# A change to a kernel

A Trainium2 kernel in raw Bass. Each change is traced through the code before it is run; then its result is given, and at the end why.

## The inputs

From the reference program:

~~~python
kernel_name = 'mk_cond_resid_d2_seqx_r2_10ffca'
_drawn_inputs = setup_inputs
def setup_inputs(seed: int=0):
    np.random.seed(seed)
    _w = jnp.asarray
    def _rec_inputs():
        import jax
        import jax.numpy as jnp
        _rk = jax.random.key(seed)
        x = -7.109e-05 + 0.9999 * jax.random.normal(jax.random.fold_in(_rk, 1), (8, 1024, 512), jnp.float32)
        _lenS = 1024 - jax.random.randint(jax.random.fold_in(_rk, 7), (8,), 0, max(1, 1024 // 4) + 1, jnp.int32)
        _lenS2 = 1024 - jax.random.randint(jax.random.fold_in(_rk, 8), (8,), 0, max(1, 1024 // 4) + 1, jnp.int32)
        cond_1024 = -0.00356592 + 0.997978 * jax.random.normal(jax.random.fold_in(_rk, 11), (8, 512), jnp.float32)
        return (x, cond_1024)
    x, cond_1024 = _rec_inputs()
    def _L0_cond_setup():
        import jax, jax.numpy as jnp
        import numpy as np
        import math
        N, T, D, H = (128, 256, 512, 512)
        key = jax.random.key(seed)
        k1, k2, k3, k4 = jax.random.split(key, 4)
        x = jax.random.normal(k1, (N, T, D), dtype=jnp.float32)
        h0 = jax.random.normal(k2, (N, H), dtype=jnp.float32)
        Wx = jax.random.normal(k3, (D, H), dtype=jnp.float32) / math.sqrt(D)
        Wh = jax.random.normal(k4, (H, H), dtype=jnp.float32) / math.sqrt(H)
        b = jnp.zeros((H,), dtype=jnp.float32)
        return {'x': x, 'h0': h0, 'Wx': Wx, 'Wh': Wh, 'b': b}
    _L0_cond_all = _L0_cond_setup()
    _L0_cond_in = {k: v for k, v in _L0_cond_all.items() if k in ('Wx', 'Wh', 'b')}
    del _L0_cond_all
    def _L1_cond_setup():
        import jax, jax.numpy as jnp
        import numpy as np
        N, T, D, H = (128, 256, 512, 512)
        key = jax.random.key(seed)
        k1, k2, k3, k4 = jax.random.split(key, 4)
        x = jax.random.normal(k1, (N, T, D), dtype=jnp.float32)
        h0 = jax.random.normal(k2, (N, H), dtype=jnp.float32)
        Wx = jax.random.normal(k3, (D, H), dtype=jnp.float32) / np.sqrt(D)
        Wh = jax.random.normal(k4, (H, H), dtype=jnp.float32) / np.sqrt(H)
        b = jnp.zeros((H,), dtype=jnp.float32)
        return {'x': x, 'h0': h0, 'Wx': Wx, 'Wh': Wh, 'b': b}
    _L1_cond_all = _L1_cond_setup()
    _L1_cond_in = {k: v for k, v in _L1_cond_all.items() if k in ('Wx', 'Wh', 'b')}
    del _L1_cond_all
    return {'x': x, 'cond_1024': cond_1024, 'L0_cond_Wx': _L0_cond_in['Wx'], 'L0_cond_Wh': _L0_cond_in['Wh'], 'L0_cond_b': _L0_cond_in['b'], 'L1_cond_Wx': _L1_cond_in['Wx'], 'L1_cond_Wh': _L1_cond_in['Wh'], 'L1_cond_b': _L1_cond_in['b']}
def setup_inputs(seed=0):
    import zlib
    import numpy as np
    out = dict(_drawn_inputs(seed))
    spreads = {'L0_cond_b': (0.0, 0.1), 'L1_cond_b': (0.0, 0.1)}
    factors = {}
    for name, (base, spread) in spreads.items():
        noise = np.random.default_rng([zlib.crc32(name.encode()), seed]).standard_normal(out[name].shape)
        drawn = base * np.exp(spread * noise) if base else spread * noise
        out[name] = jnp.asarray(drawn.astype(out[name].dtype))
    for name, factor in factors.items():
        out[name] = (out[name] * factor).astype(out[name].dtype)
    return out
~~~

## The kernel

This version passes the check below.

~~~python
from contextlib import ExitStack
import numpy as np
import concourse.bass as bass
from concourse import mybir
F32 = mybir.dt.float32
BF16 = mybir.dt.bfloat16
ALU = mybir.AluOpType
ACT = mybir.ActivationFunctionType
AX = mybir.AxisListType
P = 128
B, T, D = 8, 1024, 512
KC = D // P
KB = 2
PARTS = 3
QG = 4
S4 = 4
ROWS = S4 * B
COLS = KC * B
GRP = S4 * COLS
NG = T // S4
DMA = 16
RING = 8
HALF = 4 * (P + B)
LAG = RING
WARM = 8
FIRST = 2
AFTER = T // RING - 1
END = AFTER + 3
LAYERS = (0, 1)
def number(l, s):
    n = s - LAG * l
    return n if 0 <= n < T else None
ORDER = [(l, n) for s in range(T + LAG) for l in LAYERS if (n := number(l, s)) is not None]
STEP_AT = {step: i + 1 for i, step in enumerate(ORDER)}
PROJECT = (((0, 0), (0, 1)), ((0, 2), (1, 0)), ((1, 1), (1, 2)), ((1, 3), (0, 3)))
BLOCKS = ((0, 1, 2), (1, 0, 2), (2, 1, 3), (3, 1, 2))
LOWEST = (0, 0, 1, 1)
def build(nc, x, h_init, weights, out):
    ctx = ExitStack()
    with ctx:
        def sb(name, shape, dt=F32):
            return ctx.enter_context(nc.sbuf_tensor(name, shape, dt))
        def psum(name):
            return ctx.enter_context(nc.psum_tensor(name, [P, 512], F32))
        def sem(name):
            return ctx.enter_context(nc.semaphore(name))
        def upper(ap):
            return ap.bitcast(BF16).rearrange("p (n two) -> p n two", two=2)[:, :, 1]
        wx = [sb(f"wx{l}", [P, KC, D]) for l in LAYERS]
        wh = [sb(f"wh{l}", [P, KC, D]) for l in LAYERS]
        bias = [sb(f"bias{l}", [P, P]) for l in LAYERS]
        wh_rest = sb("wh_rest", [P, KB * D])
        wh_part = sb("wh_part", [P, PARTS, KB * D], BF16)
        zeros = sb("zeros", [P, P], BF16)
        ones = sb("ones", [P, P])
        mask = sb("mask", [P, P])
        h_first = sb("h_first", [P, COLS])
        h = [sb(f"h{l}", [P, 2 * HALF + B]) for l in LAYERS]
        z1 = [sb(f"z1_{i}", [P, COLS]) for i in range(2)]
        zt = [[sb(f"zt{l}_{i}", [P, P]) for i in range(2)] for l in LAYERS]
        x_pe, x_dve, x_mid, x_out = ([sb(f"{name}{j}", [P, GRP]) for j in range(2)]
                                     for name in ("x_pe", "x_dve", "x_mid", "x_out"))
        ps0 = [psum(f"ps0_{i}") for i in range(2)]
        ps_xw1 = [psum(f"ps_xw1_{i}") for i in range(2)]
        ps_rec1 = [psum(f"ps_rec1_{i}") for i in range(2)]
        s_wx0 = [sem(f"wx0_loaded{k}") for k in range(KC)]
        s_wx1 = sem("wx1_loaded")
        s_wh = [sem(f"wh_loaded{l}") for l in LAYERS]
        s_wrest = sem("wh_rest_made")
        s_wpart = sem("wh_part_made")
        s_bias = sem("bias_loaded")
        s_zeros = sem("zeros_made")
        s_ones = sem("ones_made")
        s_mask = sem("mask_made")
        s_marked = sem("banks_marked")
        s_clear = sem("cleared")
        s_first = sem("h_first_loaded")
        s_hinit = sem("h_first_placed")
        s_hrest = sem("h_first_rest")
        s_hsplit = sem("h_first_split")
        x_first = [sem(f"x_first{j}") for j in range(2)]
        s_seed = sem("first_banks_seeded")
        seed0_done = [sem(f"seed0_done{j}") for j in range(2)]
        seed1_done = sem("seed1_done")
        proj1_done = sem("proj1_done")
        zt1_done = sem("zt1_done")
        z1_done = sem("z1_done")
        rest_done = sem("rest_done")
        split_done = [sem(f"split_done{j}") for j in range(2)]
        rec_done = sem("rec_done")
        zt0_done = sem("zt0_done")
        x_used = sem("x_pe_used")
        mid_done = sem("mid_done")
        out_done = sem("out_done")
        h_last = sem("h_last")
        x_pe_loaded = [sem(f"x_pe_loaded{j}") for j in range(2)]
        x_dve_loaded = [sem(f"x_dve_loaded{j}") for j in range(2)]
        out_free = [sem(f"out_free{j}") for j in range(2)]
        h_done = [sem(f"h_done{j}") for j in range(2)]
        def h_count(l, n):
            s = n + LAG * l
            steps = [(m, t) for t in range(s - s % S4, s + 1) for m in LAYERS
                     if number(m, t) is not None and (m, number(m, t)) != (0, T - 1)]
            return h_done[s // S4 % 2], steps.index((l, s)) + 1
        def split_count(n):
            s = n + LAG
            return split_done[s // S4 % 2], s % S4 + 1
        block = ctx.enter_context(nc.Block())
        def window(n):
            w = n % RING
            return w // 4 * HALF + w % 4 * P + (32 if w % 4 == 3 else 0), B * ((n + 1) % 4)
        def h_step(l, n):
            at, _ = window(n)
            return h[l][:, at:at + P].rearrange("p (k r) -> p k r", r=ROWS)
        def h_of(l, n):
            off = window(n)[1]
            return h_step(l, n)[:, :, off:off + B]
        def h_group(l, c):
            at = c % 2 * HALF + B
            return h[l][:, at:at + HALF].rearrange("p (s z) -> p s z", s=S4)[:, :, 0:P].rearrange(
                "p s (k r) -> p s k r", r=ROWS)[:, :, :, 0:B]
        def h1_bits(n):
            at, _ = window(n)
            return h[1][:, at:at + P].bitcast(BF16).rearrange("p (k r two) -> p k r two", r=ROWS, two=2)[:, :, :, 1]
        def h1_cols(n, part):
            at = BLOCKS[(n + 1) % S4][part] * B
            return slice(at, at + B)
        def x_group(xs, c):
            return xs[c % 2][:, :].rearrange("p (k s b) -> p s k b", s=S4, b=B)
        @block.sync
        def _(sp):
            def load(xs, loaded, c):
                sp.dma_start(xs[c % 2][:, :], x[:, c, :]).then_inc(loaded[c % 2], DMA)
            sp.dma_start(x_pe[0][:, :], x[:, 0, :]).then_inc(x_first[0], DMA)
            for k in range(KC):
                sp.dma_start(wx[0][:, k, :], weights[0][0][:, k, :]).then_inc(s_wx0[k], DMA)
            sp.dma_start(x_pe[1][:, :], x[:, 1, :]).then_inc(x_first[1], DMA)
            load(x_dve, x_dve_loaded, 0)
            load(x_dve, x_dve_loaded, 1)
            sp.wait_ge(s_wh[0], DMA)
            sp.dma_start(wh[1][:, :, :], weights[1][1]).then_inc(s_wh[1], DMA)
            sp.dma_start(wx[1][:, :, :], weights[1][0]).then_inc(s_wx1, DMA)
            for c in range(1, NG + 4):
                if c >= 4:
                    sp.wait_ge(out_done, c - 3)
                    sp.dma_start(out[:, c - 4, :], x_out[c % 2][:, :]).then_inc(out_free[c % 2], DMA)
                if 2 <= c < NG:
                    sp.wait_ge(mid_done, c - 1)
                    load(x_dve, x_dve_loaded, c)
                if 2 <= c + 1 < NG:
                    sp.wait_ge(x_used, c)
                    load(x_pe, x_pe_loaded, c + 1)
            for e in out_free:
                sp.wait_ge(e, NG // 2 * DMA)
        @block.tensor
        def _(pe):
            def rows(bank, g):
                return bank[32 * g:32 * g + 32, 0:P]
            def project(l, c, k):
                src = (x_mid if l else x_pe)[c % 2][:, k * ROWS:(k + 1) * ROWS]
                bank = (ps_xw1 if l else ps0)[c % 2]
                for g in range(QG):
                    mm = pe.matmul(rows(bank, g), src, wx[l][:, k, g * P:(g + 1) * P], start=False, stop=False,
                                   skip_group_check=True, tile_position=(0, 32 * g))
                if k == KC - 1:
                    mm.then_inc(proj1_done if l else x_used, 1)
            def recur0(n):
                if n:
                    pe.wait_ge(*h_count(0, n - 1))
                for k in range(KC):
                    for g in range(QG):
                        mm = pe.matmul(rows(ps0[n // S4 % 2], g), h_step(0, n - 1)[:, k, :],
                                       wh[0][:, k, g * P:(g + 1) * P], start=False, stop=k == KC - 1,
                                       skip_group_check=True, tile_position=(0, 32 * g))
                mm.then_inc(rec_done, 1)
            def recur1(n):
                bank = ps_rec1[n % 2]
                if n:
                    pe.wait_ge(*h_count(1, n - 1))
                else:
                    pe.wait_ge(s_wh[1], DMA)
                    pe.wait_ge(seed1_done, 1)
                for k in range(KB, KC):
                    for g in range(QG):
                        pe.matmul(rows(bank, g), h_step(1, n - 1)[:, k, :], wh[1][:, k, g * P:(g + 1) * P],
                                  start=False, stop=False, skip_group_check=True, tile_position=(0, 32 * g))
                if n:
                    pe.wait_ge(*split_count(n - 1))
                else:
                    pe.wait_ge(s_hsplit, 1)
                    pe.wait_ge(s_wpart, PARTS)
                for k in range(KB):
                    for i in range(PARTS):
                        for g in range(QG):
                            at = k * D + g * P
                            mm = pe.matmul(rows(bank, g), h1_bits(n - 1)[:, k, :], wh_part[:, i, at:at + P],
                                           start=False, stop=k == KB - 1 and i == PARTS - 1, skip_group_check=True,
                                           tile_position=(0, 32 * g))
                mm.then_inc(rec_done, 1)
            def projection(s, half):
                l, k = PROJECT[s % S4][half]
                c = (s - 5) // S4 if l else s // S4 + 1
                if 0 <= c < NG:
                    if k == 0 and (l, c) == (0, 1):
                        pe.wait_ge(x_first[1], DMA)
                    if k == 0 and l == 0 and c >= 2:
                        pe.wait_ge(seed0_done[c % 2], 1)
                    if k == 0 and (l, c) == (1, 0):
                        pe.wait_ge(s_wx1, DMA)
                        pe.wait_ge(mid_done, 1)
                    project(l, c, k)
            def turn(r):
                for s in range(RING * r, RING * (r + 1)):
                    if (n := number(0, s)) is not None:
                        recur0(n)
                    projection(s, 0)
                    if (n := number(1, s)) is not None:
                        recur1(n)
                    projection(s, 1)
            pe.wait_ge(s_zeros, 1)
            for i in range(WARM):
                for bank in (*ps0, *ps_xw1, *ps_rec1):
                    for g in range(QG):
                        mm = pe.matmul(rows(bank, g), zeros[:, 0:ROWS], zeros[:, :], start=True, stop=False,
                                       skip_group_check=True, tile_position=(0, 32 * g))
            mm.then_inc(s_marked, 1)
            pe.wait_ge(x_first[0], DMA)
            pe.wait_ge(s_seed, 1)
            for k in range(KC):
                pe.wait_ge(s_wx0[k], DMA)
                project(0, 0, k)
            pe.wait_ge(s_wh[0], DMA)
            pe.wait_ge(s_hinit, 2)
            pe.wait_ge(s_seed, 4)
            for r in range(FIRST):
                turn(r)
            with pe.Fori(0, AFTER - FIRST, 1):
                turn(FIRST)
            for r in range(AFTER, END):
                turn(r)
        @block.scalar
        def _(act):
            def seed(l, c):
                return act.activation((ps_xw1 if l else ps0)[c % 2][:, 0:P], bias[l][:, :], ACT.Copy)
            def begin1(n):
                c, t = n // S4, n % S4
                if t == 0:
                    act.wait_ge(proj1_done, c + 1)
                act.activation(ps_rec1[n % 2][:, 0:P], ps_xw1[c % 2][:, 0:P], ACT.Copy,
                               scale=mask[:, 32 * t:32 * t + 1]).then_inc(seed1_done, 1)
            def tanh0(n):
                c = (n + 5) // S4
                if n % S4 == 3 and 2 <= c < NG:
                    act.wait_ge(x_pe_loaded[c % 2], DMA * (c // 2))
                act.wait_ge(zt0_done, n + 1)
                src = zt[0][n % 2][:, :].rearrange("p (k r) -> p k r", r=ROWS)
                off = B * (n % S4)
                act.activation(h_of(0, n), src[:, :, off:off + B], ACT.Tanh).then_inc(
                    h_last if n == T - 1 else h_count(0, n)[0], 1)
            def tanh1(n):
                if n % S4 == 0 and n // S4 + 1 < NG:
                    act.wait_ge(mid_done, n // S4 + 2)
                act.wait_ge(z1_done, n + 1)
                act.activation(h_of(1, n), z1[n % 2][:, :].rearrange("p (k b) -> p k b", k=KC), ACT.Tanh).then_inc(
                    h_count(1, n)[0], 1)
            def slot(s):
                last = None
                for l in LAYERS:
                    if (m := number(l, s - 1)) is not None and (l, m) != (0, T - 1):
                        last = (l, m)
                if (n := number(0, s)) is not None:
                    tanh0(n)
                    c = n // S4 + 2
                    if n % S4 == S4 - 1 and c < NG:
                        seed(0, c).then_inc(seed0_done[c % 2], 1)
                    c = (n + 3) // S4
                    if n % S4 == 1 and 2 <= c < NG:
                        act.sem_inc(seed0_done[c % 2], -1)
                if (n := number(1, s + 1)) is not None:
                    begin1(n)
                c = s // S4 - 1
                if s % S4 == 0 and 2 <= c < NG:
                    act.wait_ge(seed1_done, S4 * (c - 1))
                    seed(1, c)
                if (n := number(1, s)) is not None:
                    tanh1(n)
                if s % S4 == 0 and s:
                    done, count = h_count(*last)
                    act.sem_inc(done, -count)
            for l in LAYERS:
                act.dma_start(bias[l][:, :], weights[l][2]).then_inc(s_bias, DMA)
            act.dma_start(wh[0][:, :, :], weights[0][1]).then_inc(s_wh[0], DMA)
            act.wait_ge(s_marked, 1)
            act.wait_ge(s_bias, 2 * DMA)
            for l, c in ((0, 0), (0, 1), (1, 0), (1, 1)):
                seed(l, c).then_inc(s_seed, 1)
            act.wait_ge(s_mask, 1)
            for s in range(T + LAG):
                slot(s)
        @block.gpsimd
        def _(pool):
            pool.dma_start(h_first[:, :], h_init).then_inc(s_first, DMA)
            for l in LAYERS:
                pool.memset(h[l][:, :], 0.0).then_inc(s_clear, 1)
            pool.wait_ge(s_wh[1], DMA)
            full, rest = wh[1][:, 0:KB, :].rearrange("p k d -> p (k d)"), wh_rest[:, :]
            pool.tensor_tensor(rest, full, upper(full), ALU.subtract).then_inc(s_wrest, 1)
            pool.tensor_copy(wh_part[:, 0, :], upper(full)).then_inc(s_wpart, 1)
            pool.wait_ge(s_wrest, 1)
            pool.tensor_copy(wh_part[:, 1, :], upper(rest)).then_inc(s_wpart, 1)
            pool.tensor_tensor(wh_part[:, 2, :], rest, upper(rest), ALU.subtract).then_inc(s_wpart, 1)
        @block.vector
        def _(dve):
            def turn0(n):
                dve.wait_ge(rec_done, STEP_AT[0, n])
                dve.transpose(zt[0][n % 2][:, :], ps0[n // S4 % 2][:, 0:P]).then_inc(zt0_done, 1)
            def turn1(n):
                dve.wait_ge(rec_done, STEP_AT[1, n])
                dve.transpose(zt[1][n % 2][:, :], ps_rec1[n % 2][:, 0:P]).then_inc(zt1_done, 1)
            def total1(n):
                at = LOWEST[n % S4] * B
                dve.wait_ge(zt1_done, n + 1)
                dve.tensor_reduce(z1[n % 2][:, :].rearrange("p (k b) -> p k b", k=KC),
                                  zt[1][n % 2][:, :].rearrange("p (k r) -> p k r", r=ROWS)[
                                      :, :, at:at + PARTS * B].rearrange("p k (i b) -> p k b i", b=B),
                                  AX.X, ALU.add).then_inc(z1_done, 1)
            def rest(n, part):
                step, to, of = h_step(1, n), h1_cols(n, part), h1_cols(n, part - 1)
                return dve.tensor_tensor(step[:, 0:KB, to], step[:, 0:KB, of], h1_bits(n)[:, 0:KB, of], ALU.subtract)
            def split1(n):
                dve.wait_ge(*h_count(1, n))
                rest(n, 1).then_inc(rest_done, 1)
                dve.wait_ge(rest_done, n + 1)
                rest(n, 2).then_inc(split_count(n)[0], 1)
            def sum_mid(c):
                dve.wait_ge(x_dve_loaded[c % 2], DMA * (c // 2 + 1))
                if c >= 2:
                    dve.wait_ge(out_done, c - 1)
                if c == NG - 1:
                    dve.wait_ge(h_last, 1)
                dve.tensor_tensor(x_group(x_mid, c), x_group(x_dve, c), h_group(0, c), ALU.add).then_inc(mid_done, 1)
            def sum_out(c):
                if c >= 2:
                    dve.wait_ge(out_free[c % 2], DMA * (c // 2))
                dve.tensor_tensor(x_group(x_out, c), x_group(x_mid, c), h_group(1, c), ALU.add).then_inc(out_done, 1)
            def slot(s):
                if (n := number(0, s)) is not None:
                    turn0(n)
                if s % S4 == 0:
                    if 0 <= (c := s // S4 - 3) < NG:
                        sum_out(c)
                    if 0 <= (c := s // S4 - 1) < NG:
                        sum_mid(c)
                if (n := number(1, s)) is not None:
                    turn1(n)
                    if n % S4 == 0 and n:
                        done, count = split_count(n - 1)
                        dve.sem_inc(done, -count)
                    total1(n)
                    split1(n)
            dve.memset(zeros[:, :], 0.0).then_inc(s_zeros, 1)
            dve.memset(ones[:, :], 0.0).then_inc(s_ones, 1)
            dve.wait_ge(s_ones, 1)
            for t in range(S4):
                at = (ROWS + B) * t
                dve.memset(ones[:, at:at + B], 1.0).then_inc(s_ones, 1)
            dve.wait_ge(s_ones, 1 + S4)
            dve.transpose(mask[:, :], ones[:, :]).then_inc(s_mask, 1)
            dve.wait_ge(s_clear, 2)
            dve.wait_ge(s_first, DMA)
            for dst in (h_of(0, -1), h_of(1, -1)):
                dve.tensor_copy(dst, h_first[:, :].rearrange("p (k b) -> p k b", k=KC)).then_inc(s_hinit, 1)
            dve.wait_ge(s_hinit, 2)
            rest(-1, 1).then_inc(s_hrest, 1)
            dve.wait_ge(s_hrest, 1)
            rest(-1, 2).then_inc(s_hsplit, 1)
            for s in range(T + LAG + 1):
                slot(s)
def kernel(x, cond_1024, L0_cond_Wx, L0_cond_Wh, L0_cond_b, L1_cond_Wx, L1_cond_Wh, L1_cond_b):
    import concourse.bacc as bacc
    from concourse.bass_utils import run_bass_kernel_spmd
    packed = np.ascontiguousarray
    x, cond = np.asarray(x), np.asarray(cond_1024)
    arrays = {
        "x_t": packed(x.reshape(B, T // S4, S4, QG, KC, 32).transpose(3, 5, 1, 4, 2, 0).reshape(P, T // S4, GRP)),
        "cond_t": packed(cond.reshape(B, QG, KC, 32).transpose(1, 3, 2, 0).reshape(P, COLS)),
    }
    for l, (wx, wh, b) in enumerate(((L0_cond_Wx, L0_cond_Wh, L0_cond_b), (L1_cond_Wx, L1_cond_Wh, L1_cond_b))):
        for name, w in (("wx", wx), ("wh", wh)):
            arrays[f"{name}{l}_in"] = packed(
                np.asarray(w).reshape(QG, KC, 32, D).transpose(0, 2, 1, 3).reshape(P, KC, D))
        arrays[f"b{l}_in"] = packed(np.repeat(np.asarray(b).reshape(QG, P), 32, axis=0))
    nc = bacc.Bacc("TRN2", target_bir_lowering=False, num_devices=1)
    ap = {n: nc.dram_tensor(n, a.shape, mybir.dt.from_np(a.dtype), kind="ExternalInput").ap()
          for n, a in arrays.items()}
    out = nc.dram_tensor("out_t", (P, T // S4, GRP), F32, kind="ExternalOutput").ap()
    build(nc, ap["x_t"], ap["cond_t"], [(ap[f"wx{l}_in"], ap[f"wh{l}_in"], ap[f"b{l}_in"]) for l in (0, 1)], out)
    r = run_bass_kernel_spmd(nc, [arrays], core_ids=[0])
    got = np.asarray(r.results[0]["out_t"])
    return np.ascontiguousarray(
        got.reshape(QG, 32, T // S4, KC, S4, B).transpose(5, 2, 4, 0, 3, 1).reshape(B, T, D))
~~~

## The check

Each version is built for the chip and then run in the instruction-level simulator with its race detector on. The run must end, and the outputs must be finite and agree with the reference within bounds. A version can fail by a data race, a semaphore race, a deadlock, NaN or inf, wrong values, a read of memory that it has not written, or a refusal by the build. The simulator fills memory that was never written with NaN and refuses most reads of bytes that still belong to an earlier tile. The race detector takes semaphore waits and drains, with what follows from them, as order. Queue order serves between TensorE's matmuls and transposes, except in the row-tile case below; on another engine it does not order a compute instruction's write after an earlier compute instruction's read, whatever the distance. It also counts as data races, when nothing orders them, two engines on one PSUM bank and 32-partition quadrant, reads included; two matmuls from different row tiles of one tiling mode into one bank and quadrant; and two Pool instructions in which different Q7 cores both read or both write the same 16 partitions, the cores being counted from each operand's start partition. A wait on an engine's compute instruction covers its earlier compute instructions. Most reads of SBUF or PSUM bytes last written under another tensor's name are refused, padding included.

## Change 1, to the kernel above

~~~diff
--- before.py
+++ after.py
@@ -10,7 +10,7 @@
 P = 128
 B, T, D = 8, 1024, 512
 KC = D // P
-KB = 2
+KB = 3
 PARTS = 3
 QG = 4
 S4 = 4
@@ -30,7 +30,10 @@
 def number(l, s):
     n = s - LAG * l
     return n if 0 <= n < T else None
-ORDER = [(l, n) for s in range(T + LAG) for l in LAYERS if (n := number(l, s)) is not None]
+HALVES = (slice(2, 4), slice(0, 2))
+IN_PARTS = (slice(2, 3), slice(0, 2))
+ORDER = [(l, n, i) for s in range(T + LAG) for l in LAYERS if (n := number(l, s)) is not None
+         for i in range(1 + l)]
 STEP_AT = {step: i + 1 for i, step in enumerate(ORDER)}
 PROJECT = (((0, 0), (0, 1)), ((0, 2), (1, 0)), ((1, 1), (1, 2)), ((1, 3), (0, 3)))
 BLOCKS = ((0, 1, 2), (1, 0, 2), (2, 1, 3), (3, 1, 2))
@@ -97,14 +100,14 @@
         x_dve_loaded = [sem(f"x_dve_loaded{j}") for j in range(2)]
         out_free = [sem(f"out_free{j}") for j in range(2)]
         h_done = [sem(f"h_done{j}") for j in range(2)]
-        def h_count(l, n):
+        def h_count(l, n, i=0):
             s = n + LAG * l
-            steps = [(m, t) for t in range(s - s % S4, s + 1) for m in LAYERS
+            steps = [(m, t, j) for t in range(s - s % S4, s + 1) for m in LAYERS for j in range(1 + m)
                      if number(m, t) is not None and (m, number(m, t)) != (0, T - 1)]
-            return h_done[s // S4 % 2], steps.index((l, s)) + 1
-        def split_count(n):
+            return h_done[s // S4 % 2], steps.index((l, s, i)) + 1
+        def split_count(n, i):
             s = n + LAG
-            return split_done[s // S4 % 2], s % S4 + 1
+            return split_done[s // S4 % 2], 2 * (s % S4) + i + 1
         block = ctx.enter_context(nc.Block())
         def window(n):
             w = n % RING
@@ -173,30 +176,37 @@
                                        wh[0][:, k, g * P:(g + 1) * P], start=False, stop=k == KC - 1,
                                        skip_group_check=True, tile_position=(0, 32 * g))
                 mm.then_inc(rec_done, 1)
+            def in_parts(n, k, cols, stop):
+                for i in range(PARTS):
+                    for g in range(QG):
+                        at = k * D + g * P
+                        mm = pe.matmul(ps_rec1[n % 2][32 * g:32 * g + 32, cols], h1_bits(n - 1)[:, k, :],
+                                       wh_part[:, i, at + cols.start:at + cols.stop], start=False,
+                                       stop=stop and i == PARTS - 1, skip_group_check=True,
+                                       tile_position=(0, 32 * g))
+                return mm
             def recur1(n):
-                bank = ps_rec1[n % 2]
                 if n:
                     pe.wait_ge(*h_count(1, n - 1))
                 else:
                     pe.wait_ge(s_wh[1], DMA)
                     pe.wait_ge(seed1_done, 1)
-                for k in range(KB, KC):
-                    for g in range(QG):
-                        pe.matmul(rows(bank, g), h_step(1, n - 1)[:, k, :], wh[1][:, k, g * P:(g + 1) * P],
-                                  start=False, stop=False, skip_group_check=True, tile_position=(0, 32 * g))
+                for g in range(QG):
+                    pe.matmul(rows(ps_rec1[n % 2], g), h_step(1, n - 1)[:, KB, :],
+                              wh[1][:, KB, g * P:(g + 1) * P], start=False, stop=False, skip_group_check=True,
+                              tile_position=(0, 32 * g))
                 if n:
-                    pe.wait_ge(*split_count(n - 1))
+                    pe.wait_ge(*split_count(n - 1, 0))
                 else:
                     pe.wait_ge(s_hsplit, 1)
                     pe.wait_ge(s_wpart, PARTS)
-                for k in range(KB):
-                    for i in range(PARTS):
-                        for g in range(QG):
-                            at = k * D + g * P
-                            mm = pe.matmul(rows(bank, g), h1_bits(n - 1)[:, k, :], wh_part[:, i, at:at + P],
-                                           start=False, stop=k == KB - 1 and i == PARTS - 1, skip_group_check=True,
-                                           tile_position=(0, 32 * g))
-                mm.then_inc(rec_done, 1)
+                in_parts(n, 2, slice(0, P), False)
+                if n:
+                    pe.wait_ge(*split_count(n - 1, 1))
+                for half in HALVES:
+                    cols = slice(half.start * ROWS, half.stop * ROWS)
+                    in_parts(n, 0, cols, False)
+                    in_parts(n, 1, cols, True).then_inc(rec_done, 1)
             def projection(s, half):
                 l, k = PROJECT[s % S4][half]
                 c = (s - 5) // S4 if l else s // S4 + 1
@@ -260,14 +270,16 @@
             def tanh1(n):
                 if n % S4 == 0 and n // S4 + 1 < NG:
                     act.wait_ge(mid_done, n // S4 + 2)
-                act.wait_ge(z1_done, n + 1)
-                act.activation(h_of(1, n), z1[n % 2][:, :].rearrange("p (k b) -> p k b", k=KC), ACT.Tanh).then_inc(
-                    h_count(1, n)[0], 1)
+                for i, half in enumerate(HALVES):
+                    act.wait_ge(z1_done, 2 * n + i + 1)
+                    act.activation(h_of(1, n)[:, half, :],
+                                   z1[n % 2][:, :].rearrange("p (k b) -> p k b", k=KC)[:, half, :],
+                                   ACT.Tanh).then_inc(h_count(1, n, i)[0], 1)
             def slot(s):
                 last = None
                 for l in LAYERS:
                     if (m := number(l, s - 1)) is not None and (l, m) != (0, T - 1):
-                        last = (l, m)
+                        last = (l, m, l)
                 if (n := number(0, s)) is not None:
                     tanh0(n)
                     c = n // S4 + 2
@@ -299,6 +311,23 @@
                 slot(s)
         @block.gpsimd
         def _(pool):
+            def sum_mid(c):
+                pool.wait_ge(x_dve_loaded[c % 2], DMA * (c // 2 + 1))
+                if c >= 2:
+                    pool.wait_ge(out_done, c - 1)
+                if c == NG - 1:
+                    pool.wait_ge(h_last, 1)
+                else:
+                    pool.wait_ge(rec_done, STEP_AT[0, S4 * (c + 1), 0])
+                pool.tensor_tensor(x_group(x_mid, c), x_group(x_dve, c), h_group(0, c), ALU.add).then_inc(mid_done, 1)
+            def sum_out(c):
+                if c >= 2:
+                    pool.wait_ge(out_free[c % 2], DMA * (c // 2))
+                if c == NG - 1:
+                    pool.wait_ge(*h_count(1, T - 1, 1))
+                else:
+                    pool.wait_ge(rec_done, STEP_AT[1, S4 * (c + 1), 0])
+                pool.tensor_tensor(x_group(x_out, c), x_group(x_mid, c), h_group(1, c), ALU.add).then_inc(out_done, 1)
             pool.dma_start(h_first[:, :], h_init).then_inc(s_first, DMA)
             for l in LAYERS:
                 pool.memset(h[l][:, :], 0.0).then_inc(s_clear, 1)
@@ -306,55 +335,50 @@
             full, rest = wh[1][:, 0:KB, :].rearrange("p k d -> p (k d)"), wh_rest[:, :]
             pool.tensor_tensor(rest, full, upper(full), ALU.subtract).then_inc(s_wrest, 1)
             pool.tensor_copy(wh_part[:, 0, :], upper(full)).then_inc(s_wpart, 1)
+            sum_mid(0)
             pool.wait_ge(s_wrest, 1)
             pool.tensor_copy(wh_part[:, 1, :], upper(rest)).then_inc(s_wpart, 1)
             pool.tensor_tensor(wh_part[:, 2, :], rest, upper(rest), ALU.subtract).then_inc(s_wpart, 1)
+            for c in range(1, NG + 2):
+                if c >= 2:
+                    sum_out(c - 2)
+                if c < NG:
+                    sum_mid(c)
         @block.vector
         def _(dve):
             def turn0(n):
-                dve.wait_ge(rec_done, STEP_AT[0, n])
+                dve.wait_ge(rec_done, STEP_AT[0, n, 0])
                 dve.transpose(zt[0][n % 2][:, :], ps0[n // S4 % 2][:, 0:P]).then_inc(zt0_done, 1)
             def turn1(n):
-                dve.wait_ge(rec_done, STEP_AT[1, n])
-                dve.transpose(zt[1][n % 2][:, :], ps_rec1[n % 2][:, 0:P]).then_inc(zt1_done, 1)
+                for i, half in enumerate(HALVES):
+                    cols = slice(half.start * ROWS, half.stop * ROWS)
+                    dve.wait_ge(rec_done, STEP_AT[1, n, i])
+                    dve.transpose(zt[1][n % 2][:, cols], ps_rec1[n % 2][:, cols]).then_inc(zt1_done, 1)
             def total1(n):
                 at = LOWEST[n % S4] * B
-                dve.wait_ge(zt1_done, n + 1)
-                dve.tensor_reduce(z1[n % 2][:, :].rearrange("p (k b) -> p k b", k=KC),
-                                  zt[1][n % 2][:, :].rearrange("p (k r) -> p k r", r=ROWS)[
-                                      :, :, at:at + PARTS * B].rearrange("p k (i b) -> p k b i", b=B),
-                                  AX.X, ALU.add).then_inc(z1_done, 1)
-            def rest(n, part):
+                for i, half in enumerate(HALVES):
+                    dve.wait_ge(zt1_done, 2 * n + i + 1)
+                    dve.tensor_reduce(z1[n % 2][:, :].rearrange("p (k b) -> p k b", k=KC)[:, half, :],
+                                      zt[1][n % 2][:, :].rearrange("p (k r) -> p k r", r=ROWS)[
+                                          :, half, at:at + PARTS * B].rearrange("p k (i b) -> p k b i", b=B),
+                                      AX.X, ALU.add).then_inc(z1_done, 1)
+            def rest(n, part, tiles):
                 step, to, of = h_step(1, n), h1_cols(n, part), h1_cols(n, part - 1)
-                return dve.tensor_tensor(step[:, 0:KB, to], step[:, 0:KB, of], h1_bits(n)[:, 0:KB, of], ALU.subtract)
+                return dve.tensor_tensor(step[:, tiles, to], step[:, tiles, of], h1_bits(n)[:, tiles, of],
+                                         ALU.subtract)
             def split1(n):
-                dve.wait_ge(*h_count(1, n))
-                rest(n, 1).then_inc(rest_done, 1)
-                dve.wait_ge(rest_done, n + 1)
-                rest(n, 2).then_inc(split_count(n)[0], 1)
-            def sum_mid(c):
-                dve.wait_ge(x_dve_loaded[c % 2], DMA * (c // 2 + 1))
-                if c >= 2:
-                    dve.wait_ge(out_done, c - 1)
-                if c == NG - 1:
-                    dve.wait_ge(h_last, 1)
-                dve.tensor_tensor(x_group(x_mid, c), x_group(x_dve, c), h_group(0, c), ALU.add).then_inc(mid_done, 1)
-            def sum_out(c):
-                if c >= 2:
-                    dve.wait_ge(out_free[c % 2], DMA * (c // 2))
-                dve.tensor_tensor(x_group(x_out, c), x_group(x_mid, c), h_group(1, c), ALU.add).then_inc(out_done, 1)
+                for i, tiles in enumerate(IN_PARTS):
+                    dve.wait_ge(*h_count(1, n, i))
+                    rest(n, 1, tiles).then_inc(rest_done, 1)
+                    dve.wait_ge(rest_done, 2 * n + i + 1)
+                    rest(n, 2, tiles).then_inc(split_count(n, i)[0], 1)
             def slot(s):
                 if (n := number(0, s)) is not None:
                     turn0(n)
-                if s % S4 == 0:
-                    if 0 <= (c := s // S4 - 3) < NG:
-                        sum_out(c)
-                    if 0 <= (c := s // S4 - 1) < NG:
-                        sum_mid(c)
                 if (n := number(1, s)) is not None:
                     turn1(n)
                     if n % S4 == 0 and n:
-                        done, count = split_count(n - 1)
+                        done, count = split_count(n - 1, 1)
                         dve.sem_inc(done, -count)
                     total1(n)
                     split1(n)
@@ -371,10 +395,10 @@
             for dst in (h_of(0, -1), h_of(1, -1)):
                 dve.tensor_copy(dst, h_first[:, :].rearrange("p (k b) -> p k b", k=KC)).then_inc(s_hinit, 1)
             dve.wait_ge(s_hinit, 2)
-            rest(-1, 1).then_inc(s_hrest, 1)
+            rest(-1, 1, slice(0, KB)).then_inc(s_hrest, 1)
             dve.wait_ge(s_hrest, 1)
-            rest(-1, 2).then_inc(s_hsplit, 1)
-            for s in range(T + LAG + 1):
+            rest(-1, 2, slice(0, KB)).then_inc(s_hsplit, 1)
+            for s in range(T + LAG):
                 slot(s)
 def kernel(x, cond_1024, L0_cond_Wx, L0_cond_Wh, L0_cond_b, L1_cond_Wx, L1_cond_Wh, L1_cond_b):
     import concourse.bacc as bacc
~~~

### Trace

1. The diff, hunk by hunk.
   - `KB = 3`: `wh_rest` grows to [128, 1536] fp32 and `wh_part` to [128, 3, 1536] bf16.
   - `HALVES`, `IN_PARTS`, `ORDER`: two `rec_done` counts per layer-1 step.
   - `h_count`, `split_count`: two counts per layer-1 step on `h_done` and `split_done`.
   - `in_parts`, `recur1`: matmuls into `ps_rec1[n % 2]` by column halves, with a `rec_done` increment after each half.
   - `tanh1`, ACT `slot`: two activations; the clear uses `(l, m, l)`.
   - Pool: receives `sum_mid` and `sum_out`, with waits on `rec_done`, `h_last` and `h_done`.
   - DVE: `turn1`, `total1`, `rest` and `split1` by halves; the sums are removed and the loop is one slot shorter.

2. Space and shapes. `wh_rest` grows by 2 KiB and `wh_part` by 3 KiB per partition. The largest buffers are the four weights at 8 KiB each, so there is no space question. `full` is `wh[1][:, 0:3, :]`, flattened to 1536 columns, which matches `wh_rest`. `wh_part[:, i, at + cols.start:at + cols.stop]` peaks at 2*512 + 384 + 128 = 1536, inside the row.

3. Does each tile of `h[1]` exist before the PE reads it? The 32x32 transposes turn bank columns 64..127 into tiles 2 and 3, and columns 0..63 into tiles 0 and 1. `tanh1` writes tiles 2:4 first, then 0:2. `recur1(n)` waits `h_count(1, n - 1)`, the first half, then reads tile `KB` = 3. It waits `split_count(n - 1, 0)` before tile 2 and `split_count(n - 1, 1)` before tiles 0 and 1. `IN_PARTS` splits tile 2, then tiles 0 and 1. The order closes. For n = 0, `rest(-1, 1, slice(0, KB))` covers all three split tiles, and `s_hsplit` plus `s_wpart` at 3 guard them.

4. Do the counts match issue order? PE issue in slot 8 is recur0(8), then recur1(0) with two increments. `ORDER` gives (0,8,0) = 9, (1,0,0) = 10, (1,0,1) = 11, the same sequence. ACT issues tanh0 and then two tanh1 halves, which is the order of `steps` in `h_count`. In a full group of four slots `h_done` reaches 12, and `last = (1, m, 1)` subtracts 12. At slot 1024 the last step is (1, 1015, 1), and (0, 1023) is excluded, so 11 is subtracted. `split_done` reaches 8 per group, and `split_count(n - 1, 1)` is 8.

5. Can a clear overtake a waiter? The `h_done` clear in slot s follows `tanh1(n)`, whose wait on `z1_done` 2n+2 follows on DVE the earlier split1(n-1) waits, and follows PE's `rec_done` for n. Before layer 1 starts, slot 4's clear follows `zt0_done` 5, hence recur0(4), which had waited on h(0,3). DVE's `split_done` clear follows both `turn1(n)` waits, so PE has passed its split waits. Pool's only `h_done` wait is for (1, 1023, 1), in slot 1031; no clear of that semaphore comes after it. This closes.

6. Can Pool deadlock? `sum_mid(0)` waits `rec_done` 5, from recur0(4), while `s_wpart` is still 1. PE needs `s_wpart` 3 only in slot 8, and before that projection (1,0) in slot 5 waits `mid_done` 1, after recur0(4). `sum_mid(0)` therefore runs and Pool proceeds. In slot 12, `tanh1(4)` waits `mid_done` 3; `sum_mid(2)` follows `sum_out(0)`, which needs the first count of recur1(4), and that needs only h of step 3. No cycle. At the end `sum_mid(255)` waits `h_last` and `sum_out(255)` waits the final `h_done`.

7. Are the moved sums ordered with the writers of `h`? `rec_done` for recur0(4c+4) follows PE's wait on h(0, 4c+3). The overwrite by tanh0(4c+8) comes after tanh1(4c-4)'s wait for `mid_done` c+1 in slot 4c+4; for c = 0 it comes after begin1(0), whose `proj1_done` follows PE's `mid_done` wait. `sum_out(c)` waits for recur1(4c+4)'s first count, which comes after PE's wait `split_count(n - 1, 1)`, so both tanh halves are covered. `x_mid[c % 2]` is rewritten after recur0(4c+4), behind the projections of c-2 in slots up to 4c-1. Pool's operands are all SBUF and start at partition 0. This closes.

8. May DVE read the first half while PE fills the second? The lines on PE are:
   `for half in HALVES:` ... `in_parts(n, 0, cols, False)`, `in_parts(n, 1, cols, True).then_inc(rec_done, 1)`.
   For n = 0, `rec_done` becomes 10 after columns 64..127 of `ps_rec1[0]`. PE then issues at once 24 matmuls into columns 0..63 of `ps_rec1[0]`, in partitions 0-31, 32-63, 64-95 and 96-127. There is no wait between the halves.

9. The other side is DVE: `dve.wait_ge(rec_done, STEP_AT[1, n, i])` passes at 10 for i = 0, then `dve.transpose(zt[1][n % 2][:, cols], ps_rec1[n % 2][:, cols])` reads columns 64..127 over all 128 partitions. `psum(name)` allocates [P, 512] fp32, which is 2 KiB per partition: one whole bank. Both halves lie in that one bank, and the four quadrants are the same.

10. Does anything order the two? DVE's wait covers matmuls up to count 10 only. PE's next wait on anything that follows this transpose comes in a later recur step, after the second-half matmuls. No path runs from the transpose to those matmuls, nor from those matmuls to the transpose. Disjoint columns do not help: the Trainium skill's page on PSUM states that TensorE writes against a VectorE read in one bank and quadrant collide even at disjoint columns, and that the guard must be by bank × quadrant. The check counts exactly this as a data race.

11. Is the transpose for i = 1 affected as well? It waits for count 11, after PE's last write for step n; the next writer, `begin1(n + 2)`, comes after tanh1(n)'s second `z1_done` wait. Only the first-half transpose is exposed, on all 1024 steps.

12. Weighing. Space, counts, clears, Pool's new waits and the half-wise data flow all close. What remains is the first-half transpose of `ps_rec1[n % 2]` against the second-half matmuls in the same bank and quadrants, unordered on every schedule from layer-1 step 0. The forecast is a data race as a PSUM bank conflict between TensorE and VectorE, first in slot 8.

Verdict before the run: it fails with a data race (chance of passing: 3 in 100).

### Result

The version failed with a data race.

~~~text
PsumBankConflict: PSUM bank conflict (core 0): DVE READ(ps_rec1_0) and the earlier PE WRITE(ps_rec1_0) both use PSUM bank 4, partitions 0-31, and nothing orders them: the earlier instruction is PE instruction #465 and engine DVE is only synchronized with PE instructions through #444.
Prior Instruction I-2086 :  PE Matmult out=[dt.float32@ps_rec1_0_set:[[512, 32], [1, 64]]] in=[dt.bfloat16@wh_part_set+3584:[[4608, 128], [1, 64]], dt.bfloat16@h1_set+1985:[[2192, 128], [2, 32]]] start_tensor_calc=False stop_tensor_calc=True tile_size=(128, 32) tile_position=(0, 0) 
Current Instruction I-15812 : DVE StreamTranspose wait:S[rec_done]>=10 out=[dt.float32@zt1_0_set+64:[[128, 128], [1, 64]]] in=[dt.float32@ps_rec1_0_set+64:[[512, 128], [1, 64]]]  update:S[zt1_done]++1
~~~

## Trying a fix

Step 10 found this fault: the DVE transpose behind `S[rec_done]>=10` reads `ps_rec1_0` from column 64 and knows PE only through #444, while #465 writes columns 0..63 of bank 4, partitions 0-31. Each column half needs its own bank for each parity.

~~~diff
--- before.py
+++ after.py
@@ -66,5 +66,5 @@
         ps0 = [psum(f"ps0_{i}") for i in range(2)]
         ps_xw1 = [psum(f"ps_xw1_{i}") for i in range(2)]
-        ps_rec1 = [psum(f"ps_rec1_{i}") for i in range(2)]
+        ps_rec1 = [psum(f"ps_rec1_{i}") for i in range(2 * len(HALVES))]
         s_wx0 = [sem(f"wx0_loaded{k}") for k in range(KC)]
         s_wx1 = sem("wx1_loaded")
@@ -177,9 +177,10 @@
                                        skip_group_check=True, tile_position=(0, 32 * g))
                 mm.then_inc(rec_done, 1)
-            def in_parts(n, k, cols, stop):
+            def in_parts(n, k, j, stop):
+                cols = slice(HALVES[j].start * ROWS, HALVES[j].stop * ROWS)
                 for i in range(PARTS):
                     for g in range(QG):
                         at = k * D + g * P
-                        mm = pe.matmul(ps_rec1[n % 2][32 * g:32 * g + 32, cols], h1_bits(n - 1)[:, k, :],
+                        mm = pe.matmul(ps_rec1[2 * j + n % 2][32 * g:32 * g + 32, cols], h1_bits(n - 1)[:, k, :],
                                        wh_part[:, i, at + cols.start:at + cols.stop], start=False,
                                        stop=stop and i == PARTS - 1, skip_group_check=True,
@@ -192,8 +193,10 @@
                     pe.wait_ge(s_wh[1], DMA)
                     pe.wait_ge(seed1_done, 1)
-                for g in range(QG):
-                    pe.matmul(rows(ps_rec1[n % 2], g), h_step(1, n - 1)[:, KB, :],
-                              wh[1][:, KB, g * P:(g + 1) * P], start=False, stop=False, skip_group_check=True,
-                              tile_position=(0, 32 * g))
+                for j, half in enumerate(HALVES):
+                    cols = slice(half.start * ROWS, half.stop * ROWS)
+                    for g in range(QG):
+                        pe.matmul(ps_rec1[2 * j + n % 2][32 * g:32 * g + 32, cols], h_step(1, n - 1)[:, KB, :],
+                                  wh[1][:, KB, g * P + cols.start:g * P + cols.stop], start=False, stop=False,
+                                  skip_group_check=True, tile_position=(0, 32 * g))
                 if n:
                     pe.wait_ge(*split_count(n - 1, 0))
@@ -201,11 +204,11 @@
                     pe.wait_ge(s_hsplit, 1)
                     pe.wait_ge(s_wpart, PARTS)
-                in_parts(n, 2, slice(0, P), False)
+                for j in range(len(HALVES)):
+                    in_parts(n, 2, j, False)
                 if n:
                     pe.wait_ge(*split_count(n - 1, 1))
-                for half in HALVES:
-                    cols = slice(half.start * ROWS, half.stop * ROWS)
-                    in_parts(n, 0, cols, False)
-                    in_parts(n, 1, cols, True).then_inc(rec_done, 1)
+                for j in range(len(HALVES)):
+                    in_parts(n, 0, j, False)
+                    in_parts(n, 1, j, True).then_inc(rec_done, 1)
             def projection(s, half):
                 l, k = PROJECT[s % S4][half]
@@ -257,6 +260,9 @@
                 if t == 0:
                     act.wait_ge(proj1_done, c + 1)
-                act.activation(ps_rec1[n % 2][:, 0:P], ps_xw1[c % 2][:, 0:P], ACT.Copy,
-                               scale=mask[:, 32 * t:32 * t + 1]).then_inc(seed1_done, 1)
+                for j, half in enumerate(HALVES):
+                    cols = slice(half.start * ROWS, half.stop * ROWS)
+                    copied = act.activation(ps_rec1[2 * j + n % 2][:, cols], ps_xw1[c % 2][:, cols], ACT.Copy,
+                                            scale=mask[:, 32 * t:32 * t + 1])
+                copied.then_inc(seed1_done, 1)
             def tanh0(n):
                 c = (n + 5) // S4
@@ -354,5 +360,5 @@
                     cols = slice(half.start * ROWS, half.stop * ROWS)
                     dve.wait_ge(rec_done, STEP_AT[1, n, i])
-                    dve.transpose(zt[1][n % 2][:, cols], ps_rec1[n % 2][:, cols]).then_inc(zt1_done, 1)
+                    dve.transpose(zt[1][n % 2][:, cols], ps_rec1[2 * i + n % 2][:, cols]).then_inc(zt1_done, 1)
             def total1(n):
                 at = LOWEST[n % S4] * B
~~~

After the first `rec_done` of a step, PE writes only the second half's bank, so the DVE read has its bank alone. Two plus two plus four banks fill all eight of PSUM. The warm loop marks the new banks through `*ps_rec1`, and `seed1_done` keeps one count per step, on the second copy. The remaining risk is a hidden fault in the moved sums or counts, which recount cleanly. Chance of passing: 88 in 100.

The patched version passed the check.

The run confirms that the halves in separate banks remove the conflict and that the rest of the change passes; it was not run on a chip. The patch cures the fault and keeps the overlap, for all eight banks, 16 more matmuls per layer-1 step and a second copy in `begin1`.

"needs its own bank" is too strong: a PE wait between the halves for the first transpose of the same step would also order them, without that overlap. With a fixed count it would need a semaphore that is cleared as `split_done` is: `zt1_done` only grows, and the body under `pe.Fori` repeats its wait counts, so a fixed count on it would pass at once in later rounds.

## Why change 1 failed

The rule is in the Trainium skill's PSUM page: two engines may not use one bank and quadrant at once, even at disjoint columns. Before the change, a single `rec_done` increment after the whole step protected the transpose.

The hazard is real on a chip: that page measures a TensorE write against a VectorE read raising `PSUM_COLLISION`, mostly with wrong data read. This kernel on a chip: not run.

The trace in hindsight. The forecast before the first run was right, and steps 8 to 10 decided it.

Step 2 is false in "The largest buffers are the four weights at 8 KiB each": `wh_part` is now 3*1536*2 = 9216 bytes, or 9 KiB, per partition. The space conclusion is unaffected.

The patched version leaves the moved Pool sums, the clears and the split waits as they were and passes, which agrees with what steps 3 to 7 closed.

To carry over. When a PSUM result is released to a reader in column halves while TensorE still writes the rest, check that the halves lie in different banks or quadrants, or that a wait orders the remaining matmuls; disjoint columns in one bank and quadrant do not suffice.
